# A change to a kernel

A Trainium2 kernel in Tile for eight cores. Each change is traced through the code before it is run; then its result is given, and at the end why.

## The inputs

From the reference program:

~~~python
kernel_name = 'mk_decoder_postln_d1_seqx_r4_1c490b'
~~~

The reference program's inputs, by name, type and shape, before any split over the cores:

~~~text
x: bfloat16 [16, 256, 512]
fside_S2_0: bfloat16 [256]
ctx_2048: bfloat16 [16, 256, 512]
L0_attn_w_norm: bfloat16 [512]
L0_attn_W_in: bfloat16 [2576, 512]
L0_attn_w_conv: bfloat16 [1024, 1, 4]
L0_attn_dt_bias: bfloat16 [16]
L0_attn_A_log: bfloat16 [16]
L0_attn_W_h2i: bfloat16 [1024, 16]
L0_attn_W_out: bfloat16 [512, 1024]
L0_xattn_k: bfloat16 [32, 512]
L0_ffn_W: bfloat16 [512, 512]
L0_ffn_b: bfloat16 [512]
L0_ffn_lora_A: bfloat16 [8, 16, 512]
L0_ffn_lora_B: bfloat16 [8, 512, 16]
L0_ffn_gate_w: bfloat16 [8, 512]
L0_ffn_gate_b: bfloat16 [8]
~~~

## The kernel

This version passes the check below.

~~~python
import numpy as np
import ml_dtypes
import concourse.tile as tile
import concourse.bass as bass
from concourse import mybir
from concourse.libnrt import TRN2_NUM_CORES_PER_NODE, PhysicalAddress, get_dma_mask_from_physical, logical_to_physical_core_id
BF = mybir.dt.bfloat16
F32 = mybir.dt.float32
U16 = mybir.dt.uint16
ALU = mybir.AluOpType
ACT = mybir.ActivationFunctionType
N_CORES = 8
def _gather_plan(node_id_4):
    phys = [logical_to_physical_core_id(lg, node_id_4, trn_type="TRN2") for lg in range(TRN2_NUM_CORES_PER_NODE)]
    plan = {}
    for lg, ps in enumerate(phys):
        first = lg - lg % N_CORES
        pd = phys[first]
        total = sum(get_dma_mask_from_physical(phys[first + r], pd).bit_count() for r in range(N_CORES))
        plan[ps] = (lg % N_CORES, pd, get_dma_mask_from_physical(ps, pd), total)
    return plan
def input_shard_spec():
    ax = ("core_a", "core_b", "hbm")
    return {"x": (ax, None, None), "ctx_2048": (ax, None, None)}
def _const_table():
    I = np.eye(128)
    J = I[::-1]
    bo = np.kron(np.eye(8), np.kron(np.ones((8, 8)), np.eye(2)))
    sel16 = np.zeros((128, 256))
    for h in range(16):
        sel16[h, h * 16:(h + 1) * 16] = 1.0
    selx = np.zeros((128, 8, 16))
    for c in range(8):
        selx[:64, c, 2 * c] = 1.0 / 64
        selx[64:, c, 2 * c + 1] = 1.0 / 64
    selT = np.zeros((128, 2, 16))
    for p in range(128):
        for t in range(2):
            selT[p, t, t * 8 + p // 16] = 1.0
    t = np.concatenate([I, selx.reshape(128, -1), selT.reshape(128, -1), J, bo, 2 * I, sel16, np.repeat(I, 2, axis=1)], axis=1)
    return t.astype(ml_dtypes.bfloat16)
def kernel(tc, ins, outs):
    nc = tc.nc
    out = outs[0]
    x_d, ctx_d = ins["x"], ins["ctx_2048"]
    tabn = _const_table()
    ncol = tabn.shape[1]
    tab_d = nc.inline_tensor(tabn, name="ctab")
    iota_d = nc.inline_tensor(np.tile(np.arange(8, dtype=np.float32), (128, 1)), name="iota8")
    kpad_d = nc.dram_tensor("kpad", [32, 640], BF)
    import contextlib
    es = contextlib.ExitStack()
    with es:
        wp = es.enter_context(tc.sbuf_pool(name="w", bufs=1))
        ps = es.enter_context(tc.psum_pool(name="ps", bufs=1))
        BUFS = dict(pj=3, cv=2, acc=2, tr=1)
        TAG = dict(pbc="pj", pxi="pj", pz="pj", pdt="pj", pcv="cv", pyi="cv", pga="cv", pxt="tr", ptx="acc", pc="acc", pr="acc", pw="acc", pwarm="acc", pxm="cv", pgr="cv", py="cv", pdr="cv", pgk="cv",
                   pY="pj", pr1="acc", po="acc", pf="pj")
        def psum(name, dt=F32, shape=(128, 512)):
            t = TAG.get(name, "tr")
            return ps.tile(list(shape), dt, name=name, tag=t, bufs=BUFS[t])
        krev = wp.tile([32, 640], BF, name="krev")
        nc.gpsimd.memset(krev[:], 0.0)
        grow = wp.tile([1, 136], BF, name="grow")
        nc.gpsimd.memset(grow[:], 0.0)
        warm = wp.tile([128, 512], BF, name="warm")
        nc.vector.memset(warm[:], 0.0)
        nc.scalar.preload_act_table_set("natural_log_exp_and_others")
        x_sb = wp.tile([128, 4, 512], BF, name="x_sb")
        def ldx(p):
            for b in range(2):
                nc.sync.dma_start(out=x_sb[b:128:2, 2 * p:2 * p + 2, :], in_=x_d[b, 128 * p:128 * p + 128, :].rearrange("(q t) d -> t q d", q=2))
        tab = wp.tile([128, ncol], BF, name="tab")
        wn = wp.tile([128, 512], BF, name="wn")
        WiT = wp.tile([128, 4, 2576], BF, name="WiT")
        Wi = ins["L0_attn_W_in"]
        def wi(a, n):
            nc.sync.dma_start_transpose(out=WiT[:, :, a:a + n], in_=Wi[a:a + n, :])
        ldx(0)
        ldx(1)
        nc.sync.dma_start(out=wn[:], in_=bass.AP(tensor=ins["L0_attn_w_norm"], offset=0, ap=[[0, 128], [1, 512]]))
        nc.sync.dma_start(out=tab[:, 0:288], in_=tab_d[:, 0:288])
        wi(2048, 528)
        dtb = wp.tile([16, 1], BF, name="dtb")
        nc.gpsimd.dma_start(out=dtb[:], in_=ins["L0_attn_dt_bias"][:].unsqueeze(1))
        alog = wp.tile([128, 2], BF, name="alog")
        for t in range(2):
            nc.gpsimd.dma_start(out=alog[:, t:t + 1], in_=bass.AP(tensor=ins["L0_attn_A_log"], offset=8 * t, ap=[[1, 8], [0, 16], [1, 1]]))
        wcv = wp.tile([128, 8, 4], BF, name="wcv")
        nc.gpsimd.dma_start(out=wcv[:], in_=ins["L0_attn_w_conv"].rearrange("(c p) o k -> p c (o k)", p=128))
        wi(1024, 256)
        wi(1280, 256)
        nc.sync.dma_start(out=tab[:, 288:ncol], in_=tab_d[:, 288:ncol])
        wi(1536, 256)
        wi(1792, 256)
        kraw = wp.tile([32, 512], BF, name="kraw")
        nc.sync.dma_start(out=kraw[:], in_=ins["L0_xattn_k"][:, :])
        wi(0, 512)
        wi(512, 512)
        wh = wp.tile([128, 8, 16], BF, name="wh")
        nc.sync.dma_start(out=wh[:], in_=ins["L0_attn_W_h2i"].rearrange("(c p) h -> p c h", p=128))
        ctx = wp.tile([128, 4, 512], BF, name="ctx")
        for b in range(2):
            nc.sync.dma_start(out=ctx[b:128:2], in_=ctx_d[b].rearrange("(q t) d -> t q d", q=4))
        WoT = wp.tile([128, 8, 512], BF, name="WoT")
        nc.sync.dma_start_transpose(out=WoT[:], in_=ins["L0_attn_W_out"][:, :])
        WfT = wp.tile([128, 4, 512], BF, name="WfT")
        GA = wp.tile([128, 4, 144], BF, name="GA")
        I = tab[:, 0:128]
        SELX = tab[:, 128:256].rearrange("p (c m) -> p c m", c=8)
        SELT = tab[:, 256:288].rearrange("p (c m) -> p c m", c=2)
        J = tab[:, 288:416]
        BO = tab[:, 416:544]
        I2 = tab[:, 544:672]
        SEL16 = tab[0:16, 672:928]
        IP = tab[:, 928:1184].rearrange("p (a b) -> p a b", b=2)
        nc.gpsimd.tensor_copy(out=krev[:, 0:512], in_=kraw[:, ::-1])
        nc.sync.dma_start(out=kpad_d[:, :], in_=krev[:])
        tp = es.enter_context(tc.sbuf_pool(name="tp", bufs=3))
        Tg = []
        for g in range(4):
            Tt = tp.tile([128, 8, 512], BF, name="T", tag="T")
            Tg.append(Tt)
            nc.sync.dma_start(out=Tt[:],
                              in_=bass.AP(tensor=kpad_d, offset=g * 8 * 640, ap=[[1, 128], [640, 8], [1, 512]]))
            if g == 1:
                nc.sync.dma_start_transpose(out=WfT[:], in_=ins["L0_ffn_W"][:, :])
                nc.sync.dma_start_transpose(out=GA[:, :, 0:128], in_=ins["L0_ffn_lora_A"].rearrange("e r d -> (e r) d"))
                skip = wp.tile([128, 4], BF, name="skip")
                for q in range(4):
                    nc.sync.dma_start(out=skip[:, q:q + 1], in_=bass.AP(tensor=ins["fside_S2_0"], offset=64 * q, ap=[[1, 64], [0, 2], [1, 1]]))
                gw = wp.tile([8, 512], BF, name="gw")
                nc.sync.dma_start(out=gw[:], in_=ins["L0_ffn_gate_w"][:, :])
                brow = wp.tile([128, 512], BF, name="brow")
                nc.sync.dma_start(out=brow[:], in_=bass.AP(tensor=ins["L0_ffn_b"], offset=0, ap=[[0, 128], [1, 512]]))
                nc.sync.dma_start(out=grow[:, 128:136], in_=ins["L0_ffn_gate_b"][:].unsqueeze(0))
                lBn = wp.tile([128, 4, 8, 16], BF, name="lBn")
                for t in range(4):
                    nc.sync.dma_start(out=lBn[:, t], in_=ins["L0_ffn_lora_B"][:, t * 128:(t + 1) * 128, :].rearrange("e p r -> p e r"))
                iota = wp.tile([128, 8], F32, name="iota")
                nc.sync.dma_start(out=iota[:], in_=iota_d[:, :])
        ones = wp.tile([1, 128], BF, name="ones")
        nc.vector.memset(ones[:], 1.0)
        mhalf = wp.tile([128, 4], F32, name="mhalf")
        nc.gpsimd.memset(mhalf[:], -0.5)
        pwarm = psum("pwarm")
        for i in range(18):
            nc.tensor.matmul(pwarm[:], warm[:, 0:128], warm[:], start=True, stop=True)
        sp = es.enter_context(tc.sbuf_pool(name="s", bufs=2))
        xnT = wp.tile([128, 4, 2, 2, 128], BF, name="xnT")
        epsr = wp.tile([128, 1], F32, name="epsr")
        nc.vector.memset(epsr[:], 1.1920929e-07)
        def after(a, b):
            tc.add_manual_dep(a.ins, b.ins.name, mybir.DependencyInfo(mybir.DependencyClass.NoSync, mybir.DependencyReason.DATA), reason="order")
        last = {}
        def rms(p):
            ss = sp.tile([128, 2], F32, name="ss")
            pt = psum("ptx", BF, (128, 4, 2, 128))
            xws = []
            for l in range(2):
                junk = sp.tile([128, 512], BF, name="junk", tag="mine0", bufs=1)
                nc.scalar.activation(out=junk[:], in_=x_sb[:, 2 * p + l], func=ACT.Square, accum_out=ss[:, l:l + 1])
                xw = sp.tile([128, 512], BF, name="xw", tag="xx", bufs=4)
                nc.vector.tensor_tensor(out=xw[:], in0=x_sb[:, 2 * p + l], in1=wn[:], op=ALU.mult)
                xws.append(xw)
            lns = sp.tile([128, 2], F32, name="lns")
            nc.scalar.activation(out=lns[:], in_=ss[:], func=ACT.Ln, scale=1.0 / 512, bias=epsr[:])
            rst = sp.tile([128, 2], F32, name="rst")
            last["rms"] = nc.scalar.activation(out=rst[:], in_=lns[:], func=ACT.Exp, scale=-0.5)
            for l in range(2):
                xn = sp.tile([128, 512], BF, name="xn", tag="xx", bufs=4)
                nc.vector.tensor_scalar(out=xn[:], in0=xws[l][:], scalar1=rst[:, l:l + 1], scalar2=None, op0=ALU.mult)
                for kt in range(4):
                    nc.tensor.transpose(pt[:, kt, l], xn[:, kt * 128:(kt + 1) * 128], I)
            nc.vector.tensor_copy(out=xnT[:, :, p], in_=pt[:])
        wcv32 = wp.tile([128, 32], F32, name="wcv32")
        with tc.high_priority():
            rms(0)
        for i in range(4):
            nc.tensor.matmul(pwarm[:], warm[:, 0:128], warm[:], start=True, stop=True)
        rms(1)
        dtb32 = wp.tile([16, 1], F32, name="dtb32")
        nA = wp.tile([128, 2], F32, name="nA")
        dt16 = wp.tile([16, 512], BF, name="dt16")
        dA = wp.tile([128, 2, 2, 128, 2], F32, name="dA")
        def dt_all():
            nc.gpsimd.tensor_copy(out=dtb32[:], in_=dtb[:])
            after(nc.scalar.activation(out=nA[:], in_=alog[:], func=ACT.Exp), last["rms"])
            nc.gpsimd.tensor_scalar(out=nA[:], in0=nA[:], scalar1=-1.0, scalar2=None, op0=ALU.mult)
            pdt = psum("pdt", F32, (128, 512))
            for kt in range(4):
                nc.tensor.matmul(pdt[0:16, :], WiT[:, kt, 2048:2064], xnT[:, kt].rearrange("p a b t -> p (a b t)"), start=(kt == 0), stop=(kt == 3))
            dab = wp.tile([16, 512], F32, name="dab")
            nc.scalar.activation(out=dab[:], in_=pdt[0:16, :], func=ACT.Abs, bias=dtb32[:])
            nc.scalar.activation(out=dab[:], in_=dab[:], func=ACT.Exp, scale=-1.0)
            nc.scalar.activation(out=dab[:], in_=dab[:], func=ACT.Ln, bias=1.0)
            drl = wp.tile([16, 512], F32, name="drl")
            nc.vector.tensor_scalar(out=drl[:], in0=pdt[0:16, :], scalar1=dtb32[:], scalar2=0.0, op0=ALU.add, op1=ALU.max)
            nc.vector.tensor_tensor(out=dt16[:], in0=drl[:], in1=dab[:], op=ALU.add)
            for t in range(2):
                pd = psum("pdr")
                nc.tensor.matmul(pd[:], SEL16[:, t * 128:(t + 1) * 128], dt16[:], start=True, stop=True)
                last["dA"] = nc.scalar.activation(out=dA[:, t].rearrange("p a t b -> p (a t b)"), in_=pd[:], func=ACT.Exp, scale=nA[:, t:t + 1])
        dg = wp.tile([128, 128, 16], BF, name="dg")
        whT = wp.tile([16, 8, 128], BF, name="whT")
        def conv_setup():
            nc.gpsimd.tensor_copy(out=wcv32[:], in_=wcv[:].rearrange("p c k -> p (c k)"))
            wcp = wcv[:, 0:4].rearrange("p c k -> p (c k)").rearrange("p (a b) -> p a b", b=2)
            for h in range(2):
                qs = slice(64 * h, 64 * h + 64)
                nc.vector.tensor_tensor(out=dg[:, qs].rearrange("p m (a b) -> p m a b", b=2), in0=IP[:, qs].unsqueeze(2).broadcast_to([128, 64, 8, 2]),
                                        in1=wcp.unsqueeze(1).broadcast_to([128, 64, 8, 2]), op=ALU.mult)
            pw = psum("pw", BF, (128, 8, 128))
            for c in range(8):
                nc.tensor.transpose(pw[0:16, c], wh[:, c], I)
            nc.scalar.copy(out=whT[:], in_=pw[0:16])
        ctxT = wp.tile([128, 2, 4, 128, 2], BF, name="ctxT")
        ctxR = wp.tile([128, 2, 4, 128, 2], BF, name="ctxR")
        skip32 = wp.tile([128, 4], F32, name="skip32")
        nc.gpsimd.tensor_copy(out=skip32[:], in_=skip[:])
        BOs = wp.tile([128, 4, 128], BF, name="BOs")
        for q in range(4):
            nc.gpsimd.tensor_scalar(out=BOs[:, q], in0=BO, scalar1=skip32[:, q:q + 1], scalar2=None, op0=ALU.mult)
        def ctx_setup(p):
            pc = psum("pc", BF, (128, 4, 2, 128))
            for l in range(2):
                for kt in range(4):
                    nc.tensor.transpose(pc[:, kt, l], ctx[:, 2 * p + l, kt * 128:(kt + 1) * 128], I)
            nc.vector.tensor_copy(out=ctxT[:, p].rearrange("p k t b -> p (k t b)"), in_=pc[:].rearrange("p k l t -> p (k l t)"))
            for hf in range(2):
                pr = psum("pr")
                nc.tensor.matmul(pr[:], J, ctxT[:, p, 2 * hf:2 * hf + 2].rearrange("p k t b -> p (k t b)"), start=True, stop=True)
                nc.scalar.copy(out=ctxR[:, p, 2 * hf:2 * hf + 2].rearrange("p k t b -> p (k t b)"), in_=pr[:])
        lB = wp.tile([128, 512], BF, name="lB")
        def ffn_setup():
            pg = psum("pg", BF, (128, 4, 8))
            for kt in range(4):
                nc.tensor.transpose(pg[:, kt], gw[:, kt * 128:(kt + 1) * 128], tab[0:8, 0:8])
            nc.vector.tensor_copy(out=GA[:, :, 128:136], in_=pg[:])
            pl = psum("pl", BF, (128, 4, 128))
            for t in range(4):
                nc.tensor.transpose(pl[:, t], lBn[:, t].rearrange("p e r -> p (e r)"), I)
            nc.vector.tensor_copy(out=lB[:], in_=pl[:].rearrange("p a b -> p (a b)"))
        xiS = wp.tile([128, 8, 518], BF, name="xiS")
        nc.gpsimd.memset(xiS[:, :, 0:6], 0.0)
        hst = [wp.tile([128, 2, 128, 2], F32, name=f"hst{p}") for p in range(2)]
        kvp = es.enter_context(tc.sbuf_pool(name="kvp", bufs=1))
        st = es.enter_context(tc.sbuf_pool(name="st", bufs=4))
        eps5 = wp.tile([128, 1], F32, name="eps5")
        nc.vector.memset(eps5[:], 1e-5)
        def ln_stats(pb, on_act=True):
            s6 = st.tile([128, 6], F32, name="s6")
            nc.vector.bn_stats(out=s6[:], in_=pb[:])
            mv = st.tile([128, 2], F32, name="mv")
            nc.vector.bn_aggr(out=mv[:], in_=s6[:])
            ng = st.tile([128, 1], F32, name="ng")
            if on_act:
                nc.vector.tensor_scalar(out=ng[:], in0=mv[:, 0:1], scalar1=-1.0, scalar2=None, op0=ALU.mult)
            return mv, ng
        def ln_apply(pb, mv, ng, dst, on_act=True, split=0):
            rs2 = st.tile([128, 1], F32, name="rs2")
            nm = st.tile([128, 1], F32, name="nm")
            rs = st.tile([128, 1], F32, name="rs")
            if on_act:
                after(nc.scalar.activation(out=rs[:], in_=mv[:, 1:2], func=ACT.Ln, bias=eps5[:]), last["table"])
                nc.scalar.activation(out=rs2[:], in_=rs[:], func=ACT.Exp, scale=-0.5)
                nc.scalar.activation(out=nm[:], in_=ng[:], func=ACT.Copy, scale=rs2[:])
            else:
                nc.vector.tensor_scalar(out=rs[:], in0=mv[:, 1:2], scalar1=1e-5, scalar2=None, op0=ALU.add)
                last["pow"] = nc.gpsimd.tensor_tensor(out=rs2[:], in0=rs[:], in1=mhalf[:, 0:1], op=ALU.pow)
                nc.vector.tensor_scalar(out=nm[:], in0=mv[:, 0:1], scalar1=rs2[:], scalar2=-1.0, op0=ALU.mult, op1=ALU.mult)
            h = split if split else 0
            if split:
                nc.vector.tensor_scalar(out=dst[:, 0:h], in0=pb[:, 0:h], scalar1=mv[:, 0:1], scalar2=rs2[:], op0=ALU.subtract, op1=ALU.mult)
            nc.scalar.activation(out=dst[:, h:], in_=pb[:, h:], func=ACT.Identity, scale=rs2[:], bias=nm[:])
        def layernorm(pb, dst, on_act=True, split=0):
            ln_apply(pb, *ln_stats(pb, on_act), dst, on_act, split)
        def mamba_a(p):
            xn = xnT[:, :, p].rearrange("p k l t -> p k (l t)")
            BC = []
            for which in range(2):
                pb = psum("pbc", F32, (128, 2, 256))
                for t in range(2):
                    c0 = 2064 + which * 256 + t * 128
                    for kt in range(4):
                        nc.tensor.matmul(pb[:, t], WiT[:, kt, c0:c0 + 128], xn[:, kt], start=(kt == 0), stop=(kt == 3))
                sb = sp.tile([128, 2, 256], BF, name=f"bc{which}")
                nc.scalar.copy(out=sb[:], in_=pb[:])
                BC.append(sb)
            if p == 0:
                dt_all()
                conv_setup()
            pxm = psum("pxm")
            xsl = []
            o0 = 256 * p
            for c2 in range(4):
                pb = psum("pxi", F32, (128, 2, 256))
                for j in range(2):
                    c0 = 1024 + (c2 + 4 * j) * 128
                    for kt in range(4):
                        nc.tensor.matmul(pb[:, j], WiT[:, kt, c0:c0 + 128], xn[:, kt], start=(kt == 0), stop=(kt == 3))
                nc.scalar.copy(out=xiS[:, c2::4, 6 + o0:262 + o0], in_=pb[:])
                xs = sp.tile([128, 2, 256], BF, name="xs", bufs=4)
                xsl.append(xs)
                npe = 1
                pv = psum("pcv", F32, (128, 2, 256))
                for j in range(npe):
                    for k in range(4):
                        nc.tensor.matmul(pv[:, j], dg[:, :, (c2 + 4 * j) * 4 + k], xiS[:, c2 + 4 * j, o0 + 2 * k:o0 + 2 * k + 256], start=(k == 0), stop=(k == 3))
                silus = [nc.scalar.activation(out=xs[:, 0:npe], in_=pv[:, 0:npe], func=ACT.Silu)]
                if npe == 1:
                    c = c2 + 4
                    ca = sp.tile([128, 256], F32, name="ca")
                    nc.vector.tensor_scalar(out=ca[:], in0=xiS[:, c, o0:o0 + 256], scalar1=wcv32[:, c * 4:c * 4 + 1], scalar2=None, op0=ALU.mult)
                    for k in range(1, 4):
                        nc.vector.scalar_tensor_tensor(out=ca[:], in0=xiS[:, c, o0 + 2 * k:o0 + 2 * k + 256], scalar=wcv32[:, c * 4 + k:c * 4 + k + 1],
                                                       in1=ca[:], op0=ALU.mult, op1=ALU.add)
                    silus.append(nc.scalar.activation(out=xs[:, 1], in_=ca[:], func=ACT.Silu))
                if p == 0:
                    for a in silus:
                        after(a, last["dA"])
            for c in range(8):
                nc.tensor.matmul(pxm[0:16, 0:256], SELX[:, c], xsl[c % 4][:, c // 4], start=(c == 0), stop=(c == 7))
            g16 = sp.tile([16, 256], BF, name="g16")
            nc.vector.tensor_tensor(out=g16[:], in0=pxm[0:16, 0:256], in1=dt16[:, 256 * p:256 * p + 256], op=ALU.mult)
            pgr = psum("pgr", F32, (128, 2, 256))
            for t in range(2):
                nc.tensor.matmul(pgr[:, t], SEL16[:, t * 128:(t + 1) * 128], g16[:], start=True, stop=True)
            u = sp.tile([128, 2, 256], F32, name="u", bufs=1)
            nc.vector.tensor_tensor(out=u[:], in0=pgr[:], in1=BC[0][:], op=ALU.mult)
            for t in range(2):
                for b in range(2):
                    init = 0.0 if p == 0 else hst[0][:, t, 127, b:b + 1]
                    nc.vector.tensor_tensor_scan(out=hst[p][:, t, :, b], data0=dA[:, t, p, :, b], data1=u[:, t].rearrange("p (t b) -> p t b", b=2)[:, :, b],
                                                 initial=init, op0=ALU.mult, op1=ALU.add)
            hc = sp.tile([128, 2, 256], BF, name="hc")
            nc.vector.tensor_tensor(out=hc[:], in0=hst[p][:].rearrange("p a t b -> p a (t b)"), in1=BC[1][:], op=ALU.mult)
            py = psum("py")
            for t in range(2):
                nc.tensor.matmul(py[0:16, 0:256], SELT[:, t], hc[:, t], start=(t == 0), stop=(t == 1))
            y16 = sp.tile([16, 256], BF, name="y16")
            nc.scalar.copy(out=y16[:], in_=py[0:16, 0:256])
            return y16
        def mamba_b(p, y16):
            xn = xnT[:, :, p].rearrange("p k l t -> p k (l t)")
            zs = sp.tile([128, 8, 256], BF, name="zs")
            yz = zs
            for c2 in range(4):
                pb = psum("pz", F32, (128, 2, 256))
                for j in range(2):
                    c0 = (c2 * 2 + j) * 128
                    for kt in range(4):
                        nc.tensor.matmul(pb[:, j], WiT[:, kt, c0:c0 + 128], xn[:, kt], start=(kt == 0), stop=(kt == 3))
                a = nc.scalar.activation(out=zs[:, 2 * c2:2 * c2 + 2], in_=pb[:], func=ACT.Silu)
                last.setdefault("silu", []).append(a)
                if p == 0:
                    after(a, last["dA"])
            if p == 1:
                last["table"] = nc.scalar.preload_act_table_set("natural_log_exp_and_others")
                for a in last["silu"]:
                    after(last["table"], a)
            for c2 in range(4):
                pyi = psum("pyi", F32, (128, 2, 256))
                for j in range(2):
                    nc.tensor.matmul(pyi[:, j], whT[:, c2 * 2 + j], y16[:], start=True, stop=True)
                nc.vector.tensor_tensor(out=yz[:, 2 * c2:2 * c2 + 2], in0=pyi[:], in1=zs[:, 2 * c2:2 * c2 + 2], op=ALU.mult)
            vs = []
            for l in range(2):
                pr = psum("pr1")
                nc.tensor.matmul(pr[:], I2, x_sb[:, 2 * p + l], start=True, stop=False)
                for c in range(8):
                    nc.tensor.matmul(pr[:], yz[:, c, l * 128:(l + 1) * 128], WoT[:, c], start=False, stop=(c == 7))
                v = sp.tile([128, 512], BF, name=f"v{l}")
                layernorm(pr, v[:], on_act=(p == 1), split=256 * p)
                vs.append(v)
            return vs
        def prep(q, v):
            p, l = q // 2, q % 2
            pt = psum("pvt", BF, (128, 4, 128))
            for kt in range(4):
                nc.tensor.transpose(pt[:, kt], v[:, kt * 128:(kt + 1) * 128], I)
            vT = sp.tile([128, 4, 64, 2], BF, name="vT")
            nc.scalar.copy(out=vT[:].rearrange("p k t b -> p (k t b)"), in_=pt[:].rearrange("p k t -> p (k t)"))
            return vT
        def mkkv(q, vT, kv):
            p, l = q // 2, q % 2
            for mb in range(4):
                i0 = vT[:, mb].rearrange("p (h i) b -> p h i b", i=8).unsqueeze(3).broadcast_to([128, 8, 8, 8, 2])
                i1 = ctxT[:, p, mb, 64 * l:64 * l + 64].rearrange("p (h j) b -> p h j b", j=8).unsqueeze(2).broadcast_to([128, 8, 8, 8, 2])
                nc.vector.tensor_tensor(out=kv[:, mb].rearrange("p h (i j b) -> p h i j b", i=8, j=8), in0=i0, in1=i1, op=ALU.mult)
            return kv
        def skip_term(q, v):
            w = sp.tile([128, 512], BF, name="wsk", tag="xx", bufs=4)
            after(nc.gpsimd.tensor_tensor(out=w[:], in0=v[:], in1=ctx[:, q], op=ALU.mult), last["pow"])
            pg = psum("pgk")
            nc.tensor.matmul(pg[:], BOs[:, q], w[:], start=True, stop=True)
            s = sp.tile([128, 512], BF, name="sk", bufs=4)
            nc.scalar.copy(out=s[:], in_=pg[:])
            nc.gpsimd.tensor_tensor(out=s[:], in0=s[:], in1=ctx[:, q], op=ALU.mult)
            last["pool"] = nc.gpsimd.tensor_tensor(out=s[:], in0=s[:], in1=v[:], op=ALU.add)
            return s
        def conv_mm(q, kv, hg):
            Y = sp.tile([128, 4, 4, 128], BF, name="Y")
            for h4 in range(4):
                h = hg * 4 + h4
                py = psum("pY", F32, (128, 4, 128))
                for d in range(4):
                    nc.tensor.matmul(py[:, d:4], Tg[q][:, h, 384 - 128 * d:512 - 128 * d], kv[:, 0:4 - d, h], start=(d == 0), stop=(d == 3))
                nc.scalar.copy(out=Y[:, :, h4], in_=py[:])
            return Y
        def conv_p(q, hg, Y, P):
            p, l = q // 2, q % 2
            for lb in range(4):
                t0 = 64 * l + 32 * hg
                in1 = ctxR[:, p, lb, t0:t0 + 32].rearrange("p (h i) b -> p h i b", i=8).unsqueeze(3).broadcast_to([128, 4, 8, 8, 2])
                nc.vector.tensor_tensor(
                    out=P[:, lb, :, 64 * hg:64 * hg + 64].rearrange("p i (h j b) -> p h i j b", h=4, b=2),
                    in0=Y[:, lb].rearrange("p h (i j b) -> p h i j b", i=8, j=8), in1=in1, op=ALU.mult)
        terms = {0: 4, 1: 4, 2: 4, 3: 8}
        def presum(q, P):
            n = 8
            while n > terms[q]:
                n //= 2
                for lb in range(4):
                    e = nc.gpsimd if q < 2 else nc.vector
                    last[f"ps{q}"] = e.tensor_tensor(out=P[:, lb, 0:n], in0=P[:, lb, 0:n], in1=P[:, lb, n:2 * n], op=ALU.add)
        def isum(q, sv, P):
            po = psum("po")
            for lb in range(4):
                for i in range(terms[q]):
                    nc.tensor.matmul(po[:, lb * 128:(lb + 1) * 128], P[:, lb, i], J, start=(lb == 0 and i == 0), stop=False)
            nc.tensor.matmul(po[:], I, sv[:], start=False, stop=True)
            return po
        def ln3(q, po, mv, ng, split=0):
            o = sp.tile([128, 512], BF, name="x3", tag="xx", bufs=4)
            ln_apply(po, mv, ng, o[:], split=split)
            return o
        def ffn_t(q, x3):
            pt = psum("pt3", BF, (128, 4, 128))
            for kt in range(4):
                nc.tensor.transpose(pt[:, kt], x3[:, kt * 128:(kt + 1) * 128], I)
            x3T = sp.tile([128, 4, 128], BF, name="x3T")
            if q == 3:
                nc.vector.tensor_copy(out=x3T[:, 0:2], in_=pt[:, 0:2])
                nc.scalar.copy(out=x3T[:, 2:4], in_=pt[:, 2:4])
            else:
                nc.scalar.copy(out=x3T[:], in_=pt[:])
            return x3T
        def ffn_m(q, x3, x3T):
            pga = psum("pga")
            nc.tensor.matmul(pga[:, 0:136], ones[:], grow[:], start=True, stop=False)
            for kt in range(4):
                nc.tensor.matmul(pga[:, 0:136], x3T[:, kt], GA[:, kt, 0:136], start=False, stop=(kt == 3))
            pf = psum("pf")
            nc.tensor.matmul(pf[:], ones[:], brow[0:1, :], start=True, stop=False)
            nc.tensor.matmul(pf[:], I, x3[:], start=False, stop=False)
            for kt in range(4):
                nc.tensor.matmul(pf[:], x3T[:, kt], WfT[:, kt], start=False, stop=False)
            return pga, pf
        plans = [_gather_plan(0), _gather_plan(1)]
        n_arms = TRN2_NUM_CORES_PER_NODE * (1 if plans[0] == plans[1] else 4)
        def send(q, mine, cc):
            for arm in tc.SwitchCoreId([mybir.EngineType.Pool], n=n_arms):
                rank, pd, mask, total = plans[arm.node_id_4 & 1][arm.pa.phys]
                to = PhysicalAddress.from_phys(pd)
                cc.remote_dma_fused([bass.RemoteDMATransfer(
                    dma_engine_mask=mask, srcs=[mine[:]], dsts=[bass.Dst(outg[q][:, rank], rid=to.rid, pnc=to.pnc, write_sem=cc.sems[q].sem)],
                    alu_op=bass.HOSTGEN_ALU_COPY)])
                if rank == 0:
                    cc.wait_inc(cc.sems[q], total, acquire=[outg[q]])
        def gate_a(pga):
            lg = pga[:, 128:136]
            mx = st.tile([128, 8], F32, name="mx")
            nc.vector.max(out=mx[:], in_=lg)
            th = st.tile([128, 1], F32, name="th")
            nc.scalar.activation(out=th[:], in_=mx[:, 0:1], func=ACT.Exp, scale=-1.0, bias=mx[:, 1:2])
            ix = st.tile([128, 8], U16, name="ix")
            nc.vector.max_index(out=ix[:], in_max=mx[:], in_values=lg)
            ixf = st.tile([128, 2], F32, name="ixf")
            nc.vector.tensor_copy(out=ixf[:], in_=ix[:, 0:2])
            return pga, th, ixf
        def gate_b(pga, th, ixf):
            gb = st.tile([128, 8], F32, name="gb")
            nc.vector.tensor_scalar(out=gb[:], in0=iota[:], scalar1=ixf[:, 1:2], scalar2=th[:], op0=ALU.is_equal, op1=ALU.mult)
            dn = st.tile([128, 1], F32, name="dn")
            nc.vector.tensor_scalar(out=dn[:], in0=th[:], scalar1=1.0, scalar2=None, op0=ALU.add)
            rc = st.tile([128, 1], F32, name="rc")
            nc.vector.reciprocal(out=rc[:], in_=dn[:])
            gs = st.tile([128, 8], F32, name="gs")
            nc.vector.scalar_tensor_tensor(out=gs[:], in0=iota[:], scalar=ixf[:, 0:1], in1=gb[:], op0=ALU.is_equal, op1=ALU.add)
            xa = sp.tile([128, 8, 16], BF, name="xa")
            nc.vector.scalar_tensor_tensor(out=xa[:], in0=pga[:, 0:128].rearrange("p (e r) -> p e r", e=8), scalar=rc[:],
                                           in1=gs[:].unsqueeze(2).broadcast_to([128, 8, 16]), op0=ALU.mult, op1=ALU.mult)
            return xa
        def ffn_x(xa, pf):
            pxt = psum("pxt", BF, (128, 128))
            nc.tensor.transpose(pxt[:], xa[:].rearrange("p e r -> p (e r)"), I)
            xaT = sp.tile([128, 128], BF, name="xaT")
            nc.scalar.copy(out=xaT[:], in_=pxt[:])
            nc.tensor.matmul(pf[:], xaT[:], lB[:], start=False, stop=True)
        def finish(q, pf, mv, ng, cc):
            mine = sp.tile([128, 512], BF, name="mine", tag=f"mine{q % 2}", bufs=1)
            ln_apply(pf, mv, ng, mine[:], split=(320 if q == 3 else 0))
            with tc.high_priority():
                send(q, mine, cc)
            for arm in tc.SwitchCoreId([mybir.EngineType.SP], n=n_arms):
                if arm.logical % N_CORES == 0:
                    for b in range(2):
                        nc.sync.dma_start(out=out.rearrange("(r b) (q t) d -> b q t r d", b=2, t=64)[b, q], in_=outg[q][b:128:2])
        def newP():
            return kvp.tile([128, 4, 8, 128], BF, name="P", bufs=2)
        def newkv():
            return kvp.tile([128, 4, 8, 128], BF, name="kv", bufs=2)
        ya = mamba_a(0)
        yb = mamba_a(1)
        ctx_setup(0)
        ctx_setup(1)
        ffn_setup()
        v0 = mamba_b(0, ya)
        vT0 = prep(0, v0[0])
        vT1 = prep(1, v0[1])
        v1 = mamba_b(1, yb)
        kv0 = mkkv(0, vT0, newkv())
        kv1 = mkkv(1, vT1, newkv())
        sv0 = skip_term(0, v0[0])
        sv1 = skip_term(1, v0[1])
        big = wp.tile([128, 4, 2576], BF, name="big", tag="WiT")
        bigf = big[:].rearrange("p a b -> p (a b)")
        P3t = wp.tile([128, 8, 518], BF, name="P3t", tag="xiS")
        def Pview(f):
            return f.rearrange("p (m i c) -> p m i c", m=4, i=8)
        P2 = Pview(bigf[:, 4096:8192])
        P3 = Pview(P3t[:].rearrange("p a b -> p (a b)")[:, 0:4096])
        with tc.manual_schedule(engines={mybir.EngineType.PE, mybir.EngineType.Activation, mybir.EngineType.DVE}):
            P0, P1 = newP(), newP()
            Y00 = conv_mm(0, kv0, 0)
            Y01 = conv_mm(0, kv0, 1)
            conv_p(0, 0, Y00, P0)
            conv_p(0, 1, Y01, P0)
            vT2 = prep(2, v1[0])
            kv2 = mkkv(2, vT2, newkv())
            sv2 = skip_term(2, v1[0])
            presum(0, P0)
            Y10 = conv_mm(1, kv1, 0)
            vT3 = prep(3, v1[1])
            Y11 = conv_mm(1, kv1, 1)
            conv_p(1, 0, Y10, P1)
            conv_p(1, 1, Y11, P1)
            sv3 = skip_term(3, v1[1])
            presum(1, P1)
            kv3 = mkkv(3, vT3, bigf[:, 0:4096].rearrange("p (m h c) -> p m h c", m=4, h=8))
            tc.hold_ready_signals([list(range(8))], last["ps1"].ins)
            Y20 = conv_mm(2, kv2, 0)
            Y21 = conv_mm(2, kv2, 1)
            conv_p(2, 0, Y20, P2)
            po0 = isum(0, sv0, P0)
            Y30 = conv_mm(3, kv3, 0)
            conv_p(2, 1, Y21, P2)
            l0 = ln_stats(po0)
            x30 = ln3(0, po0, *l0)
            po1 = isum(1, sv1, P1)
            presum(2, P2)
            conv_p(3, 0, Y30, P3)
            l1 = ln_stats(po1)
            t0 = ffn_t(0, x30)
            x31 = ln3(1, po1, *l1)
            Y31 = conv_mm(3, kv3, 1)
            pga0, pf0 = ffn_m(0, x30, t0)
            t1 = ffn_t(1, x31)
            po2 = isum(2, sv2, P2)
            conv_p(3, 1, Y31, P3)
            a0 = gate_a(pga0)
            g0 = gate_b(*a0)
            og = [tp.tile([128, 8, 512], BF, name="og", tag="T") for _ in range(2)]
            ogk = [newkv() for _ in range(2)]
            outg = [og[0][:], og[1][:]] + [o[:].rearrange("p m h c -> p (m h c)").rearrange("p (r f) -> p r f", r=8) for o in ogk]
            with tc.collective(replica_groups=[list(range(8))], shared_outs=outg, sems=4) as cc:
                po3 = isum(3, sv3, P3)
                l2 = ln_stats(po2)
                x32 = ln3(2, po2, *l2, split=256)
                pga1, pf1 = ffn_m(1, x31, t1)
                ffn_x(g0, pf0)
                l3 = ln_stats(po3)
                x33 = ln3(3, po3, *l3, split=320)
                t2 = ffn_t(2, x32)
                a1 = gate_a(pga1)
                m0 = ln_stats(pf0)
                finish(0, pf0, *m0, cc)
                g1 = gate_b(*a1)
                pga2, pf2 = ffn_m(2, x32, t2)
                t3 = ffn_t(3, x33)
                ffn_x(g1, pf1)
                a2 = gate_a(pga2)
                pga3, pf3 = ffn_m(3, x33, t3)
                g2 = gate_b(*a2)
                m1 = ln_stats(pf1)
                finish(1, pf1, *m1, cc)
                ffn_x(g2, pf2)
                a3 = gate_a(pga3)
                g3 = gate_b(*a3)
                ffn_x(g3, pf3)
                finish(2, pf2, *ln_stats(pf2), cc)
                finish(3, pf3, *ln_stats(pf3), cc)
~~~

## The check

Each version is built for the chip and then run in the instruction-level simulator with its race detector on. The run must end, and the outputs must be finite and agree with the reference within bounds. A version can fail by a data race, a semaphore race, a deadlock, NaN or inf, wrong values, a read of memory that it has not written, or a refusal by the build. The simulator fills memory that was never written with NaN and refuses most reads of bytes that still belong to an earlier tile. Tile gives a tile its slot at its first write; tiles of one tag take their slots in the order in which the code first writes them, while other ready work may be reordered; a deadlock over slots is found when the kernel is built.

## Change 1, to the kernel above

~~~diff
--- before.py
+++ after.py
@@ -33,10 +33,10 @@
     for c in range(8):
         selx[:64, c, 2 * c] = 1.0 / 64
         selx[64:, c, 2 * c + 1] = 1.0 / 64
-    selT = np.zeros((128, 2, 16))
+    selT = np.zeros((128, 2, 128))
     for p in range(128):
         for t in range(2):
-            selT[p, t, t * 8 + p // 16] = 1.0
+            selT[p, t, t * 8 + p // 16::32] = 1.0
     t = np.concatenate([I, selx.reshape(128, -1), selT.reshape(128, -1), J, bo, 2 * I, sel16, np.repeat(I, 2, axis=1)], axis=1)
     return t.astype(ml_dtypes.bfloat16)
 def kernel(tc, ins, outs):
@@ -79,7 +79,7 @@
         ldx(0)
         ldx(1)
         nc.sync.dma_start(out=wn[:], in_=bass.AP(tensor=ins["L0_attn_w_norm"], offset=0, ap=[[0, 128], [1, 512]]))
-        nc.sync.dma_start(out=tab[:, 0:288], in_=tab_d[:, 0:288])
+        nc.sync.dma_start(out=tab[:, 0:512], in_=tab_d[:, 0:512])
         wi(2048, 528)
         dtb = wp.tile([16, 1], BF, name="dtb")
         nc.gpsimd.dma_start(out=dtb[:], in_=ins["L0_attn_dt_bias"][:].unsqueeze(1))
@@ -90,30 +90,36 @@
         nc.gpsimd.dma_start(out=wcv[:], in_=ins["L0_attn_w_conv"].rearrange("(c p) o k -> p c (o k)", p=128))
         wi(1024, 256)
         wi(1280, 256)
-        nc.sync.dma_start(out=tab[:, 288:ncol], in_=tab_d[:, 288:ncol])
+        nc.sync.dma_start(out=tab[:, 512:ncol], in_=tab_d[:, 512:ncol])
         wi(1536, 256)
         wi(1792, 256)
         kraw = wp.tile([32, 512], BF, name="kraw")
         nc.sync.dma_start(out=kraw[:], in_=ins["L0_xattn_k"][:, :])
         wi(0, 512)
         wi(512, 512)
-        wh = wp.tile([128, 8, 16], BF, name="wh")
-        nc.sync.dma_start(out=wh[:], in_=ins["L0_attn_W_h2i"].rearrange("(c p) h -> p c h", p=128))
+        wh = wp.tile([128, 8, 32], BF, name="wh")
+        nc.gpsimd.memset(wh[:, :, 16:32], 0.0)
+        nc.sync.dma_start(out=wh[:, :, 0:16], in_=ins["L0_attn_W_h2i"].rearrange("(c p) h -> p c h", p=128))
+        ctxi = nc.dram_tensor("ctxi", [512, 512], BF)
+        nc.sync.dma_start(out=ctxi.rearrange("(t b) d -> t b d", b=2), in_=ctx_d.rearrange("b t d -> t b d"))
         ctx = wp.tile([128, 4, 512], BF, name="ctx")
-        for b in range(2):
-            nc.sync.dma_start(out=ctx[b:128:2], in_=ctx_d[b].rearrange("(q t) d -> t q d", q=4))
         WoT = wp.tile([128, 8, 512], BF, name="WoT")
         nc.sync.dma_start_transpose(out=WoT[:], in_=ins["L0_attn_W_out"][:, :])
+        ctxT = wp.tile([128, 4, 512], BF, name="ctxT")
+        ctxR = wp.tile([128, 4, 512], BF, name="ctxR")
+        ctr = nc.dram_tensor("ctr", [128, 2048], BF)
+        ctrev = nc.dram_tensor("ctrev", [128, 2048], BF)
+        nc.sync.dma_start_transpose(out=ctxT[:], in_=ctxi[:, :])
         WfT = wp.tile([128, 4, 512], BF, name="WfT")
         GA = wp.tile([128, 4, 144], BF, name="GA")
         I = tab[:, 0:128]
         SELX = tab[:, 128:256].rearrange("p (c m) -> p c m", c=8)
-        SELT = tab[:, 256:288].rearrange("p (c m) -> p c m", c=2)
-        J = tab[:, 288:416]
-        BO = tab[:, 416:544]
-        I2 = tab[:, 544:672]
-        SEL16 = tab[0:16, 672:928]
-        IP = tab[:, 928:1184].rearrange("p (a b) -> p a b", b=2)
+        SELT = tab[:, 256:512].rearrange("p (c m) -> p c m", c=2)
+        J = tab[:, 512:640]
+        BO = tab[:, 640:768]
+        I2 = tab[:, 768:896]
+        SEL16 = tab[0:16, 896:1152]
+        IP = tab[:, 1152:1408].rearrange("p (a b) -> p a b", b=2)
         nc.gpsimd.tensor_copy(out=krev[:, 0:512], in_=kraw[:, ::-1])
         nc.sync.dma_start(out=kpad_d[:, :], in_=krev[:])
         tp = es.enter_context(tc.sbuf_pool(name="tp", bufs=3))
@@ -123,7 +129,12 @@
             Tg.append(Tt)
             nc.sync.dma_start(out=Tt[:],
                               in_=bass.AP(tensor=kpad_d, offset=g * 8 * 640, ap=[[1, 128], [640, 8], [1, 512]]))
+            if g == 0:
+                nc.sync.dma_start(out=ctr[:, :], in_=ctxT[:].rearrange("p k t -> p (k t)"))
+                nc.sync.dma_start(out=ctrev.rearrange("p (k t) -> k p t", k=4), in_=ctr[::-1, :].rearrange("p (k t) -> k p t", k=4))
+                nc.sync.dma_start(out=ctx[:], in_=ctxi.rearrange("(q p) d -> p q d", q=4))
             if g == 1:
+                nc.sync.dma_start(out=ctxR[:].rearrange("p k t -> p (k t)"), in_=ctrev[:, :])
                 nc.sync.dma_start_transpose(out=WfT[:], in_=ins["L0_ffn_W"][:, :])
                 nc.sync.dma_start_transpose(out=GA[:, :, 0:128], in_=ins["L0_ffn_lora_A"].rearrange("e r d -> (e r) d"))
                 skip = wp.tile([128, 4], BF, name="skip")
@@ -202,7 +213,7 @@
                 nc.tensor.matmul(pd[:], SEL16[:, t * 128:(t + 1) * 128], dt16[:], start=True, stop=True)
                 last["dA"] = nc.scalar.activation(out=dA[:, t].rearrange("p a t b -> p (a t b)"), in_=pd[:], func=ACT.Exp, scale=nA[:, t:t + 1])
         dg = wp.tile([128, 128, 16], BF, name="dg")
-        whT = wp.tile([16, 8, 128], BF, name="whT")
+        whT = wp.tile([128, 2, 128], BF, name="whT")
         def conv_setup():
             nc.gpsimd.tensor_copy(out=wcv32[:], in_=wcv[:].rearrange("p c k -> p (c k)"))
             wcp = wcv[:, 0:4].rearrange("p c k -> p (c k)").rearrange("p (a b) -> p a b", b=2)
@@ -210,29 +221,20 @@
                 qs = slice(64 * h, 64 * h + 64)
                 nc.vector.tensor_tensor(out=dg[:, qs].rearrange("p m (a b) -> p m a b", b=2), in0=IP[:, qs].unsqueeze(2).broadcast_to([128, 64, 8, 2]),
                                         in1=wcp.unsqueeze(1).broadcast_to([128, 64, 8, 2]), op=ALU.mult)
-            pw = psum("pw", BF, (128, 8, 128))
+            pw = psum("pw", BF, (128, 2, 128))
             for c in range(8):
-                nc.tensor.transpose(pw[0:16, c], wh[:, c], I)
-            nc.scalar.copy(out=whT[:], in_=pw[0:16])
-        ctxT = wp.tile([128, 2, 4, 128, 2], BF, name="ctxT")
-        ctxR = wp.tile([128, 2, 4, 128, 2], BF, name="ctxR")
+                g = 32 * (c % 4)
+                nc.tensor.transpose(pw[g:g + 32, c // 4], wh[:, c], I)
+            nc.scalar.copy(out=whT[:], in_=pw[:])
         skip32 = wp.tile([128, 4], F32, name="skip32")
         nc.gpsimd.tensor_copy(out=skip32[:], in_=skip[:])
         BOs = wp.tile([128, 4, 128], BF, name="BOs")
         for q in range(4):
             nc.gpsimd.tensor_scalar(out=BOs[:, q], in0=BO, scalar1=skip32[:, q:q + 1], scalar2=None, op0=ALU.mult)
-        def ctx_setup(p):
-            pc = psum("pc", BF, (128, 4, 2, 128))
-            for l in range(2):
-                for kt in range(4):
-                    nc.tensor.transpose(pc[:, kt, l], ctx[:, 2 * p + l, kt * 128:(kt + 1) * 128], I)
-            nc.vector.tensor_copy(out=ctxT[:, p].rearrange("p k t b -> p (k t b)"), in_=pc[:].rearrange("p k l t -> p (k l t)"))
-            for hf in range(2):
-                pr = psum("pr")
-                nc.tensor.matmul(pr[:], J, ctxT[:, p, 2 * hf:2 * hf + 2].rearrange("p k t b -> p (k t b)"), start=True, stop=True)
-                nc.scalar.copy(out=ctxR[:, p, 2 * hf:2 * hf + 2].rearrange("p k t b -> p (k t b)"), in_=pr[:])
         lB = wp.tile([128, 512], BF, name="lB")
         def ffn_setup():
+            wd = bass.AP(tensor=WfT[:].tensor, offset=WfT[:].offset, ap=[WfT[:].ap[0], [640, 4], [1, 128]])
+            nc.gpsimd.tensor_tensor(out=wd, in0=wd, in1=I.unsqueeze(1).broadcast_to([128, 4, 128]), op=ALU.add)
             pg = psum("pg", BF, (128, 4, 8))
             for kt in range(4):
                 nc.tensor.transpose(pg[:, kt], gw[:, kt * 128:(kt + 1) * 128], tab[0:8, 0:8])
@@ -337,9 +339,9 @@
             nc.vector.tensor_tensor(out=hc[:], in0=hst[p][:].rearrange("p a t b -> p a (t b)"), in1=BC[1][:], op=ALU.mult)
             py = psum("py")
             for t in range(2):
-                nc.tensor.matmul(py[0:16, 0:256], SELT[:, t], hc[:, t], start=(t == 0), stop=(t == 1))
-            y16 = sp.tile([16, 256], BF, name="y16")
-            nc.scalar.copy(out=y16[:], in_=py[0:16, 0:256])
+                nc.tensor.matmul(py[:, 0:256], SELT[:, t], hc[:, t], start=(t == 0), stop=(t == 1))
+            y16 = sp.tile([128, 256], BF, name="y16")
+            nc.scalar.copy(out=y16[:], in_=py[:, 0:256])
             return y16
         def mamba_b(p, y16):
             xn = xnT[:, :, p].rearrange("p k l t -> p k (l t)")
@@ -362,7 +364,9 @@
             for c2 in range(4):
                 pyi = psum("pyi", F32, (128, 2, 256))
                 for j in range(2):
-                    nc.tensor.matmul(pyi[:, j], whT[:, c2 * 2 + j], y16[:], start=True, stop=True)
+                    c = c2 * 2 + j
+                    g = 32 * (c % 4)
+                    nc.tensor.matmul(pyi[:, j], whT[g:g + 32, c // 4], y16[g:g + 32], start=True, stop=True, tile_position=(g, 0))
                 nc.vector.tensor_tensor(out=yz[:, 2 * c2:2 * c2 + 2], in0=pyi[:], in1=zs[:, 2 * c2:2 * c2 + 2], op=ALU.mult)
             vs = []
             for l in range(2):
@@ -386,7 +390,7 @@
             p, l = q // 2, q % 2
             for mb in range(4):
                 i0 = vT[:, mb].rearrange("p (h i) b -> p h i b", i=8).unsqueeze(3).broadcast_to([128, 8, 8, 8, 2])
-                i1 = ctxT[:, p, mb, 64 * l:64 * l + 64].rearrange("p (h j) b -> p h j b", j=8).unsqueeze(2).broadcast_to([128, 8, 8, 8, 2])
+                i1 = ctxT[:, mb, 128 * q:128 * q + 128].rearrange("p (h j b) -> p h j b", j=8, b=2).unsqueeze(2).broadcast_to([128, 8, 8, 8, 2])
                 nc.vector.tensor_tensor(out=kv[:, mb].rearrange("p h (i j b) -> p h i j b", i=8, j=8), in0=i0, in1=i1, op=ALU.mult)
             return kv
         def skip_term(q, v):
@@ -411,8 +415,8 @@
         def conv_p(q, hg, Y, P):
             p, l = q // 2, q % 2
             for lb in range(4):
-                t0 = 64 * l + 32 * hg
-                in1 = ctxR[:, p, lb, t0:t0 + 32].rearrange("p (h i) b -> p h i b", i=8).unsqueeze(3).broadcast_to([128, 4, 8, 8, 2])
+                t0 = 128 * q + 64 * hg
+                in1 = ctxR[:, lb, t0:t0 + 64].rearrange("p (h i b) -> p h i b", i=8, b=2).unsqueeze(3).broadcast_to([128, 4, 8, 8, 2])
                 nc.vector.tensor_tensor(
                     out=P[:, lb, :, 64 * hg:64 * hg + 64].rearrange("p i (h j b) -> p h i j b", h=4, b=2),
                     in0=Y[:, lb].rearrange("p h (i j b) -> p h i j b", i=8, j=8), in1=in1, op=ALU.mult)
@@ -453,7 +457,6 @@
                 nc.tensor.matmul(pga[:, 0:136], x3T[:, kt], GA[:, kt, 0:136], start=False, stop=(kt == 3))
             pf = psum("pf")
             nc.tensor.matmul(pf[:], ones[:], brow[0:1, :], start=True, stop=False)
-            nc.tensor.matmul(pf[:], I, x3[:], start=False, stop=False)
             for kt in range(4):
                 nc.tensor.matmul(pf[:], x3T[:, kt], WfT[:, kt], start=False, stop=False)
             return pga, pf
@@ -513,8 +516,6 @@
             return kvp.tile([128, 4, 8, 128], BF, name="kv", bufs=2)
         ya = mamba_a(0)
         yb = mamba_a(1)
-        ctx_setup(0)
-        ctx_setup(1)
         ffn_setup()
         v0 = mamba_b(0, ya)
         vT0 = prep(0, v0[0])
~~~

### Trace

**Step 1. The hunks.**
- `selT` grows to (128, 2, 128); a one is written at `t * 8 + p // 16::32`.
- The first `tab` DMA covers columns 0:512, the second 512:ncol.
- `wh` becomes [128, 8, 32], with a Pool memset of columns 16:32 and the DMA into 0:16.
- DRAM tensors `ctxi`, `ctr`, `ctrev` are new; `ctx` is loaded from `ctxi`; `ctxT` and `ctxR` are [128, 4, 512], filled by DMA.
- The table slices move: SELT, J, BO, I2, SEL16, IP.
- `whT` becomes [128, 2, 128]; `pw` is (128, 2, 128), tag "acc", with outputs at partitions 0/32/64/96.
- `ctx_setup` and its calls go, so `pc` and `pr` are no longer drawn from "acc".
- `ffn_setup` adds the identity onto diagonal blocks of `WfT`; `ffn_m` loses the `x3` matmul.
- `py` and `y16` use 128 partitions.
- The `pyi` matmuls (tag "cv") use K=32 slices with `tile_position=(g, 0)`.
- `mkkv` and `conv_p` index the new context layout.

**Step 2. Table columns.** Widths are 128, 8*16=128, 2*128=256, 128, 128, 128, 256, 256. The starts are 0, 128, 256, 512, 640, 768, 896, 1152, and the end is 1408. SELT 256:512, J 512:640, BO 640:768, I2 768:896, SEL16 896:1152 and IP 1152:1408 all agree. The two DMAs split at 512 and cover every column.

**Step 3. Head replication.** For p=0, t=0 the ones are at 0, 32, 64, 96. For p=127, t=1 the base is 8+7=15, so 15, 47, 79, 111. Columns 16..31 of each group stay zero. `py[:, 0:256]` is M=128, fully written by the t=0 matmul with start and accumulated by t=1. So `y16[g + h]` holds head h for h<16 and zero for the rest. No NaN can enter through the padding rows.

**Step 4. Weight transposes.** `wh[:, c]` is [128, 32]: 16 columns from the DMA and 16 from the memset, disjoint bytes, all written. For c=0 the output is `pw[0:32, 0]`, for c=3 `pw[96:128, 0]`, for c=7 `pw[96:128, 1]`. Every quadrant of both 128-column groups is written before `nc.scalar.copy(out=whT[:], in_=pw[:])`. These transposes contract all 128 rows, so they differ by column tile only. The PSUM page of the Trainium skill allows different column tiles to use one bank at once on disjoint partitions. c=0 and c=4 share a column tile and run in queue order. No accumulation takes place in this bank.

**Step 5. Context order.** `ctxi` row 2t+b holds `ctx_d[b, t]`. Formerly `ctx[2t+b, q]` held `ctx_d[b, 64q+t]`. Now `ctx[p, q]` is row 128q+p, and 128q+2t+b = 2(64q+t)+b, the same element. The transpose gives `ctxT[p, k, row] = ctxi[row, 128k+p]`. For q=3, `mkkv` reads 384:512, split as 8 h, 8 j, 2 b, which is 128 elements. `conv_p` at q=3, hg=1 starts at 384+64=448 and reads 64 as 4 h, 8 i, 2 b. Both end at 512.

**Step 6. Reversal through DRAM.** `ctr` takes `ctxT` flat. `ctrev` takes `ctr[::-1, :]`, so row p holds row 127-p, which is what multiplication by J gave. `ctxR` loads that. Is each DRAM read ordered behind its write? Queue order alone would not do it: the DMA page says a later DMA may read stale data unless it waits on the earlier semaphore. These are named tensors accessed through Tile, which follows read-after-write dependencies and emits the semaphores; `kpad_d` takes the same kind of round trip. In code order, the `ctr` write follows the `ctxT` transpose, the `ctrev` write follows `ctr`, and the `ctxR` load in g==1 follows `ctrev` in g==0. The k-outer form uses at most four engines, which costs time only. Its destination is DRAM, so partition steps are not involved.

**Step 7. Diagonal add.** `wd` steps 640 over `WfT` rows of 4*512=2048. Block kt begins at 512kt+128kt, the diagonal block; the last element is 1920+127=2047, inside the row. Partitions come from dim 0. Pool touches SBUF only. Product `x3T` times this block supplies `x3`, replacing the removed matmul. Rounding 1+w to bf16 costs at most about 2^-8 relative on the residual, small beside the bf16 outputs. The `pf` group still starts with the `brow` matmul and ends in `ffn_x`, so its flags stay whole.

**Step 8. Space.** `tab` adds 448 bytes per partition and `wh` adds 256, while `whT` falls from 2048 to 512. `ctxT` and `ctxR` remain 4096 each. The total falls.

**Step 9. The `pyi` matmuls.** The lines are `g = 32 * (c % 4)` and `nc.tensor.matmul(pyi[:, j], whT[g:g + 32, c // 4], y16[g:g + 32], start=True, stop=True, tile_position=(g, 0))`. Shapes first: stationary [32, 128], moving [32, 256], output 128 partitions by 256 fp32. Both operands start at g, matching the row position, and the output starts at partition 0, matching column 0. The values would be right: 16 live rows and 16 zero rows.

Now the banks. `pyi` is (128, 2, 256) fp32, which is 2048 bytes, exactly one bank. Trips:
- c2=0: c=0 at row tile 0 into bytes 0..1023, c=1 at row tile 32 into bytes 1024..2047 of the same bank.
- c2=1: c=2 at 64 and c=3 at 96, in the other "cv" slot.
- c2=3: c=6 at 64 and c=7 at 96, again one bank.

May the two matmuls of a trip overlap? The tensor engine page says small-K matmuls in distinct row groups run concurrently, starting about 4 ns apart. Each streams 256 columns, far longer than 4 ns. They therefore write one bank and all four quadrants at the same time.

**Step 10. Does anything separate them?** Disjoint columns do not help: a collision is by bank and quadrant. The PSUM page states that different row tiles may not access one bank at once, that software must synchronise them, and that such writes raise `PSUM_COLLISION` from four fp32 columns upward. In the code, the loop over j places the two matmuls back to back with no instruction on another engine between them; the vector multiply reading `pyi` comes after both. Tile gives two TensorE instructions queue order only, which does not cover different row tiles. In-order start and completion does not prevent simultaneous writing. This suspicion does not close.

**Step 11. Remaining places.** The removed `pc` and `pr` took their readers with them, so no wait is orphaned, and "acc" keeps two slots for `ptx`, `pw`, `pr1`, `po`, `pwarm`. Remote sends and collective semaphores are unchanged.

**Step 12. Weighing.** Layout, values, space and DRAM order close. The open fault is in `mamba_b`: on all four trips of c2, in both calls, two matmuls from different row tiles write one PSUM bank with no wait between. It is present on every schedule that leaves a pair adjacent and is met first at c=0 and c=1 of `mamba_b(0, ya)`. The forecast is a reported PSUM bank conflict. The remaining doubt is whether the detector models row-tile overlap; if it does not, the values would agree and the version would pass.

Verdict before the run: it fails with a data race (chance of passing: 22 in 100).

### Result

The version failed with a data race.

~~~text
concourse.bass_interp.WorkerRaceCondition: Worker process crashed during simulation: 1 (exit code 1), 2 (exit code 1), 3 (exit code 1), 4 (exit code 1), 5 (exit code 1), 6 (exit code 1), 7 (exit code 1), 8 (exit code 1)
Worker 1 raised bass_rust.PsumBankConflict: PSUM bank conflict (core 0): PE WRITE(pyi_666) and the earlier PE WRITE(pyi_666) both use PSUM bank 5, partitions 0-31, and nothing orders them: the earlier instruction is PE instruction #528 and engine PE is only synchronized with PE instructions through #488. PSUM collision: two Tensor Engine matmuls from different row tiles (stationary operands at SBUF partitions 0 and 32, tiling mode 32x128) write the same PSUM bank quadrant (partitions 0-127 and 0-127) without ordering. The PE array runs different row tiles of one tiling mode concurrently; on tr [cut]
Prior Instruction I-667 :  PE Matmult out=[dt.float32@pyi_666_set:[[512, 128], [1, 256]]] in=[dt.bfloat16@y16_469_set:[[256, 32], [1, 256]], dt.bfloat16@whT_275_set:[[256, 32], [1, 128]]] start_tensor_calc=True stop_tensor_calc=True tile_size=(32, 128) tile_position=(0, 0) ldweights=False  layer=timed_kernel
Current Instruction I-668 :  PE Matmult out=[dt.float32@pyi_666_set+256:[[512, 128], [1, 256]]] in=[dt.bfloat16@y16_469_set+8192:[[256, 32], [1, 256]], dt.bfloat16@whT_275_set+8192:[[256, 32], [1, 128]]] start_tensor_calc=True stop_tensor_calc=True tile_size=(32, 128) tile_position=(32, 0) ldweights=False  update:S[PE_88]+=2 layer=timed_kernel
Prior Instruction Traceback:
File "kernel.py", line 520, in kernel
v0 = mamba_b(0, ya)
File "kernel.py", line 369, in mamba_b
nc.tensor.matmul(pyi[:, j], whT[g:g + 32, c // 4], y16[g:g + 32], start=True, stop=True, tile_position=(g, 0))
~~~

## Trying a fix

Steps 9 and 10 found this: I-667 (row tile 0) and I-668 (row tile 32) write bank 5 through pyi_666, the c=0, c=1 pair. Each pyi pair needs one row tile; packing heads by c // 2 supplies it and keeps K=32. The message is cut.

~~~diff
--- before.py
+++ after.py
@@ -224,6 +224,6 @@
             pw = psum("pw", BF, (128, 2, 128))
             for c in range(8):
-                g = 32 * (c % 4)
-                nc.tensor.transpose(pw[g:g + 32, c // 4], wh[:, c], I)
+                g = 32 * (c // 2)
+                nc.tensor.transpose(pw[g:g + 32, c % 2], wh[:, c], I)
             nc.scalar.copy(out=whT[:], in_=pw[:])
         skip32 = wp.tile([128, 4], F32, name="skip32")
@@ -365,7 +365,6 @@
                 pyi = psum("pyi", F32, (128, 2, 256))
                 for j in range(2):
-                    c = c2 * 2 + j
-                    g = 32 * (c % 4)
-                    nc.tensor.matmul(pyi[:, j], whT[g:g + 32, c // 4], y16[g:g + 32], start=True, stop=True, tile_position=(g, 0))
+                    g = 32 * c2
+                    nc.tensor.matmul(pyi[:, j], whT[g:g + 32, j], y16[g:g + 32], start=True, stop=True, tile_position=(g, 0))
                 nc.vector.tensor_tensor(out=yz[:, 2 * c2:2 * c2 + 2], in0=pyi[:], in1=zs[:, 2 * c2:2 * c2 + 2], op=ALU.mult)
             vs = []
~~~

Both matmuls of a pyi tile now use row tile 32 * c2. Neighbouring trips use two different cv slots, and a reused slot waits for the vector multiply. The transposes still fill all of pw, and chunk 2 * c2 + j sits at group c2, column block j. No space is added. The remaining risk is a later fault hidden by this stop, chiefly the hand-built WfT pattern or the rounding of its diagonal; both look sound. Chance of passing: 86 in 100.

The patched version passed the check.

The run confirms that the detector finds no unordered row-tile writes and that the values stay in bounds; the patched version was not run on a chip. The patch cures the fault and keeps the K=32 packing. It gives up overlap inside a pair; matmuls of neighbouring trips may still overlap, in different banks. "Each pyi pair needs one row tile" is too strong: separate banks or a wait between the two would also do. "Packing heads by c // 2" misnames what is packed: `c` counts the eight 128-row chunks of `L0_attn_W_h2i`, and each group of 32 rows holds all 16 heads.

## Why change 1 failed

The rule that decides the case is on the PSUM page of the Trainium skill: different row tiles may not write one bank and quadrant at the same time, and software has to keep them apart. Before the change, every `pyi` matmul had `whT` and `y16` starting at partition 0, so one row position served them all. A chip would be harmed: the page measures error 1004 for such writes of four or more fp32 columns, and these have 256.

The trace in hindsight. The forecast was right, by the real cause. Steps 9 and 10 decided it.

Step 7's "costs at most about 2^-8 relative on the residual" holds while w is small, since the error is at most about 2^-8 of (1+w), times `x3`. Its "small beside the bf16 outputs" is too strong, because that error is about the size of one bf16 rounding. The passing run shows that the check accepts it.

Step 12's doubt about row-tile overlap is settled: the detector models it. Step 6 rested on Tile tracking DRAM dependencies; the patched version passed with those lines untouched.

To carry over. When a small-K matmul is split over row tiles, check that matmuls of one tiling mode from different `tile_position` rows never write the same quadrant of one PSUM bank without a wait or an explicit drain between them, even at disjoint columns.
